# Per-tile staging of the DVE-transposed adjacency tiles: slots of `turned`, and what orders their reuse between DVE, ACT and Pool

A Trainium2 kernel in raw Bass, reviewed for correctness before it was run.

## The reference

~~~python
import numpy as np
import jax
import jax.numpy as jnp
def _softmax(x, axis=-1):
    return jax.nn.softmax(x, axis=axis)
def _gelu(x):
    return jax.nn.gelu(x, approximate=True)
def _silu(x):
    return jax.nn.silu(x)
def _sigmoid(x):
    return jax.nn.sigmoid(x)
def _layernorm(x, axis=-1, eps=1e-05):
    m = jnp.mean(x, axis=axis, keepdims=True)
    v = jnp.var(x, axis=axis, keepdims=True)
    return (x - m) / jnp.sqrt(v + eps)
def _scatter_add(tgt, idx, src, axis=0):
    return tgt.at[idx].add(src)
def _segment_sum(src, seg, n):
    return jax.ops.segment_sum(src, seg, n)
kernel_name = 'mk_adj_resnorm_d1_adj_r2_a5696c'
def setup_inputs(seed: int=0):
    np.random.seed(seed)
    _w = jnp.asarray
    def _rec_inputs():
        import jax
        import jax.numpy as jnp
        _gk = jax.random.key(seed)
        x = -0.0005207 + 1.001 * jax.random.normal(jax.random.fold_in(_gk, 1), (4096, 128), jnp.float32)
        _a = jax.random.bernoulli(jax.random.fold_in(_gk, 2), 0.000488281, (4096, 4096))
        _a = jnp.logical_or(_a, jnp.swapaxes(_a, -1, -2))
        _a = jnp.logical_or(_a, jnp.eye(4096, dtype=bool))
        _af = _a.astype(jnp.float32)
        _af = _af * jax.random.uniform(jax.random.fold_in(_gk, 3), (4096, 4096), jnp.float32, 0.05, 5.41998)
        adj = _af
        return (x, adj)
    x, adj = _rec_inputs()
    def _L0_gnn_setup():
        import jax, jax.numpy as jnp
        import numpy as np
        N = 4096
        C = 128
        key = jax.random.key(seed)
        k1, k2, k3 = jax.random.split(key, 3)
        x = jax.random.normal(k1, (N, C), dtype=jnp.float32)
        evals = jax.random.uniform(k2, (N,), dtype=jnp.float32)
        evecs = jax.random.normal(k3, (N, N), dtype=jnp.float32)
        t = jnp.ones((1,), dtype=jnp.float32)
        return {'x': x, 'evals': evals, 'evecs': evecs, 't': t}
    _L0_gnn_all = _L0_gnn_setup()
    _L0_gnn_in = {k: v for k, v in _L0_gnn_all.items() if k in ('evals', 't')}
    del _L0_gnn_all
    return {'x': x, 'adj': adj, 'L0_gnn_evals': _L0_gnn_in['evals'], 'L0_gnn_t': _L0_gnn_in['t']}
def reference(x, adj, L0_gnn_evals, L0_gnn_t):
    import jax
    import jax.numpy as jnp
    def _L0_gnn_ref(x, evals, evecs, t):
        import jax, jax.numpy as jnp
        import numpy as np
        N = 4096
        C = 128
        t_eff = jnp.clip(t[0], 1e-08, None)
        x_spec = jnp.einsum('nk,nc->kc', evecs, x)
        coefs = jnp.exp(-evals * t_eff)[:, None]
        out = jnp.einsum('nk,kc->nc', evecs, coefs * x_spec)
        return out
    x = _layernorm(x + _L0_gnn_ref(x, L0_gnn_evals, adj, L0_gnn_t), axis=-1)
    return x
_drawn_inputs = setup_inputs
def setup_inputs(seed=0):
    import zlib
    import numpy as np
    out = dict(_drawn_inputs(seed))
    spreads = {}
    factors = {}
    for name, (base, spread) in spreads.items():
        noise = np.random.default_rng([zlib.crc32(name.encode()), seed]).standard_normal(out[name].shape)
        drawn = base * np.exp(spread * noise) if base else spread * noise
        out[name] = jnp.asarray(drawn.astype(out[name].dtype))
    for name, factor in factors.items():
        out[name] = (out[name] * factor).astype(out[name].dtype)
    return out
~~~

## The kernel before

This version failed with a data race:

~~~text
RaceCondition: Single-core race (core 0)
WRITE(turned) without proper synchronization with prior op READ(turned) which is DVE instruction #65, but this WRITE is only synchronized with DVE instructions through #64.
Prior Instruction I-1977 : DVE TensorTensor wait:S[at_hi_ready]>=R[DVE_tmp_1974] out=[dt.float32r@at_lo_set:[[2048, 128], [1, 512]]] in=[dt.float32@turned_set:[[1024, 128], [1, 512]], dt.float32@at_hi_set:[[2048, 128], [1, 512]]] op=AluOpType.subtract  update:S[at_lo_ready_dve]++1
Current Instruction I-1978 : DVE StreamTranspose out=[dt.float32@turned_set:[[1024, 128], [1, 512]]] in=[dt.float32@again_set+64:[[4096, 128], [128, 16], [1, 32]]]  update:S[at_turned]++1
~~~

~~~python
from contextlib import ExitStack
import concourse.bass as bass
from concourse import mybir
F32 = mybir.dt.float32
F32R = mybir.dt.float32r
ALU = mybir.AluOpType
ACT = mybir.ActivationFunctionType
P = 128
Q = 32
W = 512
U = W // P
BUFFERS = 4
KEPT = 8
PASSING = 2
TURN = 16
EPS = 1e-5
T_MIN = 1e-8
def heat_layernorm(nc: bass.Bass, x: bass.AP, adj: bass.AP, evals: bass.AP, t: bass.AP, out: bass.AP):
    N, C = x.shape
    G = N // W
    B = N // W
    GROUPS = B * G
    TILES = GROUPS * U
    LAG = G + 1
    KT = N // P
    TURNS = (GROUPS - LAG) // TURN
    TT = TURN * U
    LEAD = LAG * U
    TAIL = TILES - LEAD
    assert C == P and N % W == 0 and TURN == 2 * G == 2 * KEPT and B % 2 == 0 and LAG % 2 == 1
    def rows(a, g):
        if g % 2 == 0:
            return a.rearrange("(g p u) c -> g p u c", p=P, u=U)[g]
        return a.rearrange("(g u p) c -> g p u c", p=P, u=U)[g]
    adj_by_quadrant = adj.rearrange("(g m r) k -> g r m k", r=Q, m=W // Q)
    with ExitStack() as ctx:
        def sb(name, shape, dt=F32):
            return ctx.enter_context(nc.sbuf_tensor(name, shape, dt))
        def sem(name):
            return ctx.enter_context(nc.semaphore(name))
        kept = sb("kept", [P, KEPT, U, W])
        passing = sb("passing", [P, PASSING, U, W])
        again = sb("again", [P, PASSING, W // Q, P])
        turned = sb("turned", [P, 2, W])
        x_hi = sb("x_hi", [P, G, U, C], F32R)
        x_lo = sb("x_lo", [P, G, U, C], F32R)
        acc = sb("acc", [P, G, W])
        a_hi = sb("a_hi", [P, BUFFERS, W], F32R)
        a_lo = sb("a_lo", [P, BUFFERS, W], F32R)
        at_hi = sb("at_hi", [P, BUFFERS, W], F32R)
        at_lo = sb("at_lo", [P, BUFFERS, W], F32R)
        y_sb = sb("y_sb", [P, 2, W])
        s_hi = sb("s_hi", [P, 2, 2, U, C], F32R)
        s_lo = sb("s_lo", [P, 2, 2, U, C], F32R)
        ident = sb("ident", [P, P])
        evals_sb = sb("evals_sb", [KT, 2, P])
        t_sb = sb("t_sb", [KT, 1])
        neg_t = sb("neg_t", [KT, 1])
        coef_rows = sb("coef_rows", [KT, 2, P])
        coef = sb("coef", [P, 2, KT])
        eps_sb = sb("eps_sb", [P, 1])
        stats = sb("stats", [P, U, 6])
        mean_var = sb("mean_var", [P, 2, U, 2])
        std = sb("std", [P, 2, U])
        rstd = sb("rstd", [P, 2, U])
        shift = sb("shift", [P, 2, U])
        y_ps = ctx.enter_context(nc.psum_tensor("y_ps", [P, 2, W], F32))
        o_ps = ctx.enter_context(nc.psum_tensor("o_ps", [P, 2, W], F32))
        at_ps = ctx.enter_context(nc.psum_tensor("at_ps", [P, U, W], F32))
        x_loaded = [sem(f"x_loaded{g}") for g in range(G)]
        kept_loaded = [sem(f"kept_loaded{k}") for k in range(KEPT)]
        passing_loaded = [sem(f"passing_loaded{k}") for k in range(PASSING)]
        again_loaded = [sem(f"again_loaded{k}") for k in range(PASSING)]
        spectrum_loaded = sem("spectrum_loaded")
        out_stored = sem("out_stored")
        ident_zeroed = sem("ident_zeroed")
        ident_ready = sem("ident_ready")
        t_ready = sem("t_ready")
        eps_ready = sem("eps_ready")
        coef_rows_ready = sem("coef_rows_ready")
        coef_transposed = sem("coef_transposed")
        coef_ready = sem("coef_ready")
        x_hi_ready = sem("x_hi_ready")
        x_lo_ready = sem("x_lo_ready")
        x_transposed = sem("x_transposed")
        a_hi_ready = sem("a_hi_ready")
        a_lo_ready_dve = sem("a_lo_ready_dve")
        a_lo_ready_pool = sem("a_lo_ready_pool")
        first_done = sem("first_done")
        at_transposed = sem("at_transposed")
        at_turned = sem("at_turned")
        at_hi_ready = sem("at_hi_ready")
        at_lo_ready_dve = sem("at_lo_ready_dve")
        at_lo_ready_pool = sem("at_lo_ready_pool")
        second_done = sem("second_done")
        acc_written = sem("acc_written")
        y_copied = sem("y_copied")
        y_transposed = sem("y_transposed")
        s_scaled = sem("s_scaled")
        s_hi_ready = sem("s_hi_ready")
        s_ready = sem("s_ready")
        rows_transposed = sem("rows_transposed")
        stats_ready = sem("stats_ready")
        mean_var_ready = sem("mean_var_ready")
        std_ready = sem("std_ready")
        rstd_ready = sem("rstd_ready")
        shift_ready = sem("shift_ready")
        rows_ready = sem("rows_ready")
        def adj_tile(n):
            i = n // U
            return kept[:, i // 2 % KEPT, n % U] if i % 2 == 0 else passing[:, i // 2 % PASSING, n % U]
        def own(m):
            return m // U // 2 * U + m % U + 1
        def odd(m):
            return m // U % 2 == 1
        def on_pool(m):
            return m >= TAIL and odd(m)
        def pool_count(m):
            return sum(on_pool(k) for k in range(TAIL, m + 1))
        def finished(i):
            return i - LAG - 1 - (GROUPS - G)
        def s_made(i):
            return [(i // G - 1, i % G)] if i % G < 2 and G <= i <= GROUPS + 1 else []
        out_rows = [kept[:, 0:2].rearrange("p k u w -> p (k u) w")[:, g] for g in range(G)]
        block = ctx.enter_context(nc.Block())
        @block.sync
        def _(sp):
            def load_kept(i, turn=0):
                sp.dma_start(kept[:, i // 2 % KEPT], rows(adj, i % G)[:, :, bass.ts(turn * 2 + i // G, W)]
                             ).then_inc(kept_loaded[i // 2 % KEPT], 16)
            def load_passing(i, turn=0):
                sp.dma_start(passing[:, i // 2 % PASSING], rows(adj, i % G)[:, :, bass.ts(turn * 2 + i // G, W)]
                             ).then_inc(passing_loaded[i // 2 % PASSING], 16)
            def load_again(j, turn=0):
                for b in range(U):
                    columns = bass.ds(turn * (2 * W) + (j // G * W + b * P), P)
                    sp.dma_start(again[b * Q:(b + 1) * Q, j // 2 % PASSING], adj_by_quadrant[j % G, :, :, columns]
                                 ).then_inc(again_loaded[j // 2 % PASSING], 16)
            def step(i, turn=0):
                j = i - LAG
                if i % 2 == 1:
                    if 0 <= j and i + 7 < GROUPS:
                        sp.wait_ge(at_transposed, turn * (TT // 2) + own(j * U + U - 1))
                        load_kept(i + 7, turn)
                    if i + 4 < GROUPS:
                        sp.wait_ge(first_done, turn * TT + (i + 1) * U)
                        load_passing(i + 4, turn)
                elif 0 <= j and j + 4 < GROUPS:
                    sp.wait_ge(at_turned, turn * (TT // 2) + own(j * U + U - 1))
                    load_again(j + 4, turn)
            for i in range(LAG + 6):
                if i < G:
                    sp.dma_start(acc[:, i].rearrange("p (u c) -> p u c", u=U), rows(x, i)).then_inc(x_loaded[i], 16)
                if i % 2 == 0:
                    load_kept(i)
                elif i < 4:
                    load_passing(i)
                elif i <= LAG + 2:
                    step(i - 4)
                if i == LAG + 1:
                    load_again(1)
                if i == LAG + 3:
                    load_again(3)
            with sp.Fori(0, TURNS) as turn:
                for i in range(LAG, LAG + TURN):
                    step(i, turn)
            for i in range(LAG + TURNS * TURN, GROUPS + LAG):
                step(i)
            for g in range(G):
                sp.wait_ge(rows_ready, U * (g + 1))
                sp.dma_start(rows(out, g), out_rows[g].rearrange("p (u c) -> p u c", u=U)).then_inc(out_stored, 16)
            sp.wait_ge(out_stored, 16 * G)
        @block.gpsimd
        def _(pool):
            pool.memset(ident[:], 0.0).then_inc(ident_zeroed, 1)
            pool.wait_ge(ident_zeroed, 1)
            pool.affine_select(out=ident[:], in_=ident[:], compare_op=ALU.not_equal, fill=1.0, base=0,
                               pattern=[[-1, P]], channel_multiplier=1).then_inc(ident_ready, 1)
            def split_low(n, turn=0):
                pool.wait_ge(a_hi_ready, turn * TT + (n + 1))
                pool.tensor_tensor(a_lo[:, n % BUFFERS], adj_tile(n), a_hi[:, n % BUFFERS].bitcast(F32),
                                   ALU.subtract).then_inc(a_lo_ready_pool, 1)
            with pool.Fori(0, TURNS) as turn:
                for n in range(LEAD, LEAD + TT):
                    split_low(n, turn)
            for n in range(LEAD + TURNS * TT, TILES):
                split_low(n)
            for m in range(TAIL, TILES):
                if on_pool(m):
                    pool.wait_ge(at_hi_ready, m + 1)
                    pool.tensor_tensor(at_lo[:, m % BUFFERS], turned[:, m % 2], at_hi[:, m % BUFFERS].bitcast(F32),
                                       ALU.subtract).then_inc(at_lo_ready_pool, 1)
        @block.scalar
        def _(act):
            act.dma_start(evals_sb[:, 0], evals.rearrange("(k p) -> k p", p=P)).then_inc(spectrum_loaded, 16)
            for b in range(B):
                act.dma_start(evals_sb[b * U:(b + 1) * U, 1].rearrange("k (b c) -> k b c", c=Q),
                              evals[b * W:(b + 1) * W].rearrange("(b k c) -> k b c", k=U, c=Q)
                              ).then_inc(spectrum_loaded, 16)
            act.dma_start(t_sb[:], t.rearrange("(a b) -> a b", a=1).to_broadcast([KT, 1])).then_inc(spectrum_loaded, 16)
            act.wait_ge(spectrum_loaded, 16 * (B + 2))
            act.wait_ge(t_ready, 1)
            act.activation(coef_rows[:], evals_sb[:], ACT.Exp, scale=neg_t[:]).then_inc(coef_rows_ready, 1)
            def split_high(n, turn=0):
                i = n // U
                if n % U == 0 and i % 2 == 0:
                    act.wait_ge(kept_loaded[i // 2 % KEPT], turn * 16 + 16 * (i // 2 // KEPT + 1))
                if n % U == 0 and i % 2 == 1:
                    act.wait_ge(passing_loaded[i // 2 % PASSING],
                                turn * (16 * TURN // 2 // PASSING) + 16 * (i // 2 // PASSING + 1))
                if n >= BUFFERS:
                    act.wait_ge(first_done, turn * TT + (n + 1 - BUFFERS))
                act.activation(a_hi[:, n % BUFFERS], adj_tile(n), ACT.Copy).then_inc(a_hi_ready, 1)
            def split_high_transposed(m, turn=0):
                if odd(m):
                    act.wait_ge(at_turned, turn * (TT // 2) + own(m))
                    act.wait_ge(second_done, turn * TT + (m + 1 - BUFFERS))
                    source = turned[:, m % 2]
                else:
                    act.wait_ge(at_transposed, turn * (TT // 2) + own(m))
                    source = at_ps[:, m % U]
                act.activation(at_hi[:, m % BUFFERS], source, ACT.Copy).then_inc(at_hi_ready, 1)
            def copy_y(b, turn=0):
                act.wait_ge(first_done, turn * TT + G * U * (b + 1))
                if b >= 1:
                    act.wait_ge(s_ready, turn * 4 + 2 * b)
                act.activation(y_sb[:, 0], y_ps[:, b % 2], ACT.Copy).then_inc(y_copied, 1)
                act.activation(y_sb[:, 1].rearrange("p (k b c) -> p k b c", k=U, c=Q),
                               y_ps[:, b % 2].rearrange("p (b k c) -> p k b c", k=U, c=Q), ACT.Copy).then_inc(y_copied, 1)
            def split_s_high(b, order, turn=0):
                act.wait_ge(s_scaled, turn * 4 + (2 * b + order + 1))
                if b >= 2:
                    act.wait_ge(second_done, turn * TT + G * U * (b - 1))
                act.activation(s_hi[:, b % 2, order], y_sb[:, order].rearrange("p (u c) -> p u c", u=U), ACT.Copy).then_inc(s_hi_ready, 1)
            def deviation(g):
                act.wait_ge(mean_var_ready, g + 1)
                if g >= 2:
                    act.wait_ge(rstd_ready, g - 1)
                act.activation(std[:, g % 2], mean_var[:, g % 2, :, 1], ACT.Sqrt, bias=eps_sb[:]).then_inc(std_ready, 1)
            def normalise(g):
                act.wait_ge(shift_ready, g + 1)
                for u in range(U):
                    act.activation(out_rows[g][:, u * C:(u + 1) * C], y_ps[:, g % 2, u * C:(u + 1) * C], ACT.Identity,
                                   scale=rstd[:, g % 2, u:u + 1], bias=shift[:, g % 2, u:u + 1]).then_inc(rows_ready, 1)
            def step(i, turn=0):
                j = i - LAG
                for u in range(U):
                    if i < GROUPS:
                        split_high(i * U + u, turn)
                    for b, order in s_made(i):
                        if order == 0 and u == 1:
                            copy_y(b, turn)
                    if j >= 0:
                        split_high_transposed(j * U + u, turn)
                    for b, order in s_made(i):
                        if u == 3:
                            split_s_high(b, order, turn)
                    if u == 1 and finished(i) >= 1:
                        deviation(finished(i) - 1)
                    if u == 3 and finished(i) >= 1:
                        normalise(finished(i) - 1)
            for g in range(G):
                act.wait_ge(x_loaded[g], 16)
                act.activation(x_hi[:, g], acc[:, g].rearrange("p (u c) -> p u c", u=U), ACT.Copy).then_inc(x_hi_ready, 1)
                step(g)
            step(G)
            with act.Fori(0, TURNS) as turn:
                for i in range(LAG, LAG + TURN):
                    step(i, turn)
            act.wait_ge(eps_ready, 1)
            for i in range(LAG + TURNS * TURN, GROUPS + LAG):
                step(i)
            deviation(G - 2)
            normalise(G - 2)
            deviation(G - 1)
            normalise(G - 1)
        @block.vector
        def _(dve):
            dve.memset(eps_sb[:], EPS).then_inc(eps_ready, 1)
            dve.wait_ge(spectrum_loaded, 16 * (B + 2))
            dve.tensor_scalar(neg_t[:], t_sb[:], T_MIN, -1.0, ALU.max, ALU.mult).then_inc(t_ready, 1)
            def split_low(n):
                dve.wait_ge(a_hi_ready, n + 1)
                dve.tensor_tensor(a_lo[:, n % BUFFERS], adj_tile(n), a_hi[:, n % BUFFERS].bitcast(F32),
                                  ALU.subtract).then_inc(a_lo_ready_dve, 1)
            def turn_tile(m, turn=0):
                j = m // U
                if m % U == 0:
                    dve.wait_ge(again_loaded[j // 2 % PASSING],
                                turn * (16 * U * TURN // 2 // PASSING) + 16 * U * (j // 2 // PASSING + 1))
                before = m - 2 if m % U >= 2 else m - 2 - U
                if on_pool(before):
                    dve.wait_ge(at_lo_ready_pool, pool_count(before))
                k = m % U
                dve.transpose(turned[:, m % 2].rearrange("p (m r) -> p m r", r=Q),
                              again[:, j // 2 % PASSING, :, k * Q:(k + 1) * Q]).then_inc(at_turned, 1)
            def split_low_transposed(m, turn=0):
                dve.wait_ge(at_hi_ready, turn * TT + (m + 1))
                dve.tensor_tensor(at_lo[:, m % BUFFERS], turned[:, m % 2] if odd(m) else at_ps[:, m % U],
                                  at_hi[:, m % BUFFERS].bitcast(F32), ALU.subtract).then_inc(at_lo_ready_dve, 1)
            def accumulate(j, turn=0):
                dve.wait_ge(second_done, turn * TT + U * (j + 1))
                dve.tensor_tensor(acc[:, j % G], o_ps[:, j % 2], acc[:, j % G], ALU.add).then_inc(acc_written, 1)
            def scale_s(b, order, turn=0):
                dve.wait_ge(y_transposed, turn * 4 + (2 * b + order + 1))
                c = coef[:, order, bass.ds(turn * (2 * U) + b * U, U)].unsqueeze(2).to_broadcast([P, U, C])
                dve.tensor_tensor(y_sb[:, order].rearrange("p (u c) -> p u c", u=U),
                                  y_ps[:, b % 2].rearrange("p (u c) -> p u c", u=U), c, ALU.mult).then_inc(s_scaled, 1)
            def split_s_low(b, order, turn=0):
                dve.wait_ge(s_hi_ready, turn * 4 + (2 * b + order + 1))
                dve.tensor_tensor(s_lo[:, b % 2, order], y_sb[:, order].rearrange("p (u c) -> p u c", u=U),
                                  s_hi[:, b % 2, order].bitcast(F32), ALU.subtract).then_inc(s_ready, 1)
            def statistics(g):
                dve.wait_ge(rows_transposed, g + 1)
                for u in range(U):
                    dve.bn_stats(stats[:, u], y_ps[:, g % 2, u * C:(u + 1) * C]).then_inc(stats_ready, 1)
                dve.wait_ge(stats_ready, U * (g + 1))
                if g >= 2:
                    dve.wait_ge(std_ready, g - 1)
                for u in range(U):
                    last = dve.bn_aggr(mean_var[:, g % 2, u], stats[:, u])
                last.then_inc(mean_var_ready, 1)
            def shift_and_scale(g):
                dve.wait_ge(std_ready, g + 1)
                if g >= 2:
                    dve.wait_ge(rows_ready, U * (g - 1))
                dve.reciprocal(rstd[:, g % 2], std[:, g % 2]).then_inc(rstd_ready, 1)
                dve.wait_ge(rstd_ready, g + 1)
                dve.scalar_tensor_tensor(shift[:, g % 2], mean_var[:, g % 2, :, 0], -1.0, rstd[:, g % 2],
                                         ALU.mult, ALU.mult).then_inc(shift_ready, 1)
            def step(i, turn=0):
                j = i - LAG
                for u in range(U):
                    m = j * U + u
                    for b, order in s_made(i):
                        if u == 2:
                            scale_s(b, order, turn)
                        if u == 3:
                            split_s_low(b, order, turn)
                    if u == 0 and finished(i) >= 1:
                        shift_and_scale(finished(i) - 1)
                    if u == 3 and finished(i) >= 0:
                        statistics(finished(i))
                    if j >= 0 and m + 2 < TILES and not on_pool(m + 2):
                        split_low_transposed(m + 2, turn)
                    if j >= 0 and m + 4 < TILES and odd(m + 4):
                        turn_tile(m + 4, turn)
                if j >= 0:
                    accumulate(j, turn)
            for g in range(G):
                dve.wait_ge(x_hi_ready, g + 1)
                dve.tensor_tensor(x_lo[:, g], acc[:, g].rearrange("p (u c) -> p u c", u=U),
                                  x_hi[:, g].bitcast(F32), ALU.subtract).then_inc(x_lo_ready, 1)
                for n in range(g * U, (g + 1) * U):
                    split_low(n)
                dve.wait_ge(x_transposed, g + 1)
                dve.wait_ge(x_lo_ready, g + 1)
                dve.tensor_copy(acc[:, g], at_ps[:, g % U]).then_inc(acc_written, 1)
                if g == 0:
                    dve.wait_ge(coef_transposed, 1)
                    dve.tensor_copy(coef[:].rearrange("p o k -> p (o k)"), o_ps[:, 0, 0:2 * KT]).then_inc(coef_ready, 1)
            for n in range(G * U, LEAD):
                split_low(n)
            dve.wait_ge(coef_ready, 1)
            step(G)
            split_low_transposed(0)
            split_low_transposed(1)
            with dve.Fori(0, TURNS) as turn:
                for i in range(LAG, LAG + TURN):
                    step(i, turn)
            for i in range(LAG + TURNS * TURN, GROUPS + LAG):
                step(i)
            shift_and_scale(G - 2)
            statistics(G - 1)
            shift_and_scale(G - 1)
        @block.tensor
        def _(pe):
            pe.wait_ge(ident_ready, 1)
            def transpose_tiles(m):
                for u in range(U):
                    last = pe.transpose(at_ps[:, m % U, u * P:(u + 1) * P],
                                        kept[:, m // U // 2 % KEPT, u, m % U * P:(m % U + 1) * P], ident[:])
                last.then_inc(at_transposed, 1)
            def first_product(n, turn=0):
                i, y = n // U, y_ps[:, n // U // G % 2]
                g, u = i % G, n % U
                first, end = g == 0 and u == 0, g == G - 1 and u == U - 1
                hi, lo = a_hi[:, n % BUFFERS], a_lo[:, n % BUFFERS]
                pe.wait_ge(a_hi_ready, turn * TT + (n + 1))
                if first and i // G >= 2:
                    pe.wait_ge(s_scaled, turn * 4 + 2 * (i // G - 1))
                pe.matmul(y, x_hi[:, g, u], hi, start=first, stop=False)
                pe.matmul(y, x_lo[:, g, u], hi, start=False, stop=False)
                if n < LEAD:
                    pe.wait_ge(a_lo_ready_dve, n + 1)
                else:
                    pe.wait_ge(a_lo_ready_pool, turn * TT + (n + 1 - LEAD))
                pe.matmul(y, x_hi[:, g, u], lo, start=False, stop=end).then_inc(first_done, 1)
            def second_product(m, turn=0):
                j, k, o = m // U, m % U, o_ps[:, m // U % 2]
                s_h, s_l = s_hi[:, j // G % 2, j % 2, k], s_lo[:, j // G % 2, j % 2, k]
                hi, lo = at_hi[:, m % BUFFERS], at_lo[:, m % BUFFERS]
                if k == 0:
                    if j % G < 2:
                        pe.wait_ge(s_ready, turn * 4 + (2 * (j // G) + j % G + 1))
                    pe.wait_ge(acc_written, turn * TURN + (G + j - 1))
                pe.wait_ge(at_hi_ready, turn * TT + (m + 1))
                pe.matmul(o, s_h, hi, start=k == 0, stop=False)
                pe.matmul(o, s_l, hi, start=False, stop=False)
                if on_pool(m):
                    pe.wait_ge(at_lo_ready_pool, pool_count(m))
                elif m >= TAIL:
                    pe.wait_ge(at_lo_ready_dve, m + 1 - pool_count(m))
                else:
                    pe.wait_ge(at_lo_ready_dve, turn * TT + (m + 1))
                pe.matmul(o, s_h, lo, start=False, stop=k == U - 1).then_inc(second_done, 1)
            def transpose_y(b, order, turn=0):
                pe.wait_ge(y_copied, turn * 4 + 2 * (b + 1))
                if order == 1:
                    pe.wait_ge(s_scaled, turn * 4 + (2 * b + 1))
                for k in range(U):
                    last = pe.transpose(y_ps[:, b % 2, k * C:(k + 1) * C], y_sb[:, order, k * P:(k + 1) * P], ident[:])
                last.then_inc(y_transposed, 1)
            def transpose_rows(g):
                pe.wait_ge(acc_written, GROUPS + g + 1)
                if g >= 2:
                    pe.wait_ge(rows_ready, U * (g - 1))
                for u in range(U):
                    last = pe.transpose(y_ps[:, g % 2, u * C:(u + 1) * C], acc[:, g, u * P:(u + 1) * P], ident[:])
                last.then_inc(rows_transposed, 1)
            def step(i, turn=0):
                j = i - LAG
                for u in range(U):
                    m = j * U + u
                    if j >= 0 and m + 3 < TILES and not odd(m + 3):
                        transpose_tiles(m + 3)
                    if i < GROUPS:
                        first_product(i * U + u, turn)
                    for b, order in s_made(i):
                        if u == 1:
                            transpose_y(b, order, turn)
                    if j >= 0:
                        second_product(m, turn)
                    if u == 1 and finished(i) >= 0:
                        transpose_rows(finished(i))
            for g in range(G):
                pe.wait_ge(x_loaded[g], 16)
                if g >= U:
                    pe.wait_ge(acc_written, g - U + 1)
                for u in range(U):
                    last = pe.transpose(at_ps[:, g % U, u * P:(u + 1) * P], acc[:, g, u * C:(u + 1) * C], ident[:])
                last.then_inc(x_transposed, 1)
                if g == 0:
                    pe.wait_ge(coef_rows_ready, 1)
                    for order in range(2):
                        last = pe.transpose(o_ps[:, 0, order * KT:(order + 1) * KT], coef_rows[:, order],
                                            ident[0:KT, 0:KT])
                    last.then_inc(coef_transposed, 1)
                pe.wait_ge(x_lo_ready, g + 1)
                step(g)
            step(G)
            pe.wait_ge(acc_written, G)
            for m in range(3):
                transpose_tiles(m)
            with pe.Fori(0, TURNS) as turn:
                for i in range(LAG, LAG + TURN):
                    step(i, turn)
            for i in range(LAG + TURNS * TURN, GROUPS + LAG):
                step(i)
            transpose_rows(G - 1)
def kernel(x, adj, L0_gnn_evals, L0_gnn_t):
    import numpy as np
    from concourse import bacc
    from concourse.bass_utils import run_bass_kernel_spmd
    nc = bacc.Bacc("TRN2", target_bir_lowering=False, num_devices=1)
    given = {"x": x, "adj": adj, "evals": L0_gnn_evals, "t": L0_gnn_t}
    arrays = {name: np.ascontiguousarray(a) for name, a in given.items()}
    ins = [nc.dram_tensor(name, a.shape, mybir.dt.from_np(a.dtype), kind="ExternalInput").ap()
           for name, a in arrays.items()]
    out = nc.dram_tensor("out", arrays["x"].shape, F32, kind="ExternalOutput").ap()
    heat_layernorm(nc, *ins, out)
    return run_bass_kernel_spmd(nc, [arrays], core_ids=[0]).results[0]["out"]
~~~

## The change

The kernel computes layernorm(x + A·diag(exp(-t·evals))·Aᵀx). The transposed adjacency for the second product comes from PE transposes for even groups and from DVE 32×32 transposes of a reloaded copy for odd groups. This version gives the DVE-transposed tiles one slot for each of a group's four tiles, indexed `m % U`. A slot then comes up for reuse only eight tiles later, when existing waits already order it, so the special wait on Pool before each transpose is dropped.

~~~diff
--- before.py
+++ after.py
@@ -40,9 +40,9 @@
             return ctx.enter_context(nc.semaphore(name))
         kept = sb("kept", [P, KEPT, U, W])
         passing = sb("passing", [P, PASSING, U, W])
         again = sb("again", [P, PASSING, W // Q, P])
-        turned = sb("turned", [P, 2, W])
+        turned = sb("turned", [P, U, W])
         x_hi = sb("x_hi", [P, G, U, C], F32R)
         x_lo = sb("x_lo", [P, G, U, C], F32R)
         acc = sb("acc", [P, G, W])
         a_hi = sb("a_hi", [P, BUFFERS, W], F32R)
@@ -187,9 +187,9 @@
                 split_low(n)
             for m in range(TAIL, TILES):
                 if on_pool(m):
                     pool.wait_ge(at_hi_ready, m + 1)
-                    pool.tensor_tensor(at_lo[:, m % BUFFERS], turned[:, m % 2], at_hi[:, m % BUFFERS].bitcast(F32),
+                    pool.tensor_tensor(at_lo[:, m % BUFFERS], turned[:, m % U], at_hi[:, m % BUFFERS].bitcast(F32),
                                        ALU.subtract).then_inc(at_lo_ready_pool, 1)
         @block.scalar
         def _(act):
             act.dma_start(evals_sb[:, 0], evals.rearrange("(k p) -> k p", p=P)).then_inc(spectrum_loaded, 16)
@@ -214,9 +214,9 @@
             def split_high_transposed(m, turn=0):
                 if odd(m):
                     act.wait_ge(at_turned, turn * (TT // 2) + own(m))
                     act.wait_ge(second_done, turn * TT + (m + 1 - BUFFERS))
-                    source = turned[:, m % 2]
+                    source = turned[:, m % U]
                 else:
                     act.wait_ge(at_transposed, turn * (TT // 2) + own(m))
                     source = at_ps[:, m % U]
                 act.activation(at_hi[:, m % BUFFERS], source, ACT.Copy).then_inc(at_hi_ready, 1)
@@ -287,17 +287,14 @@
                 j = m // U
                 if m % U == 0:
                     dve.wait_ge(again_loaded[j // 2 % PASSING],
                                 turn * (16 * U * TURN // 2 // PASSING) + 16 * U * (j // 2 // PASSING + 1))
-                before = m - 2 if m % U >= 2 else m - 2 - U
-                if on_pool(before):
-                    dve.wait_ge(at_lo_ready_pool, pool_count(before))
                 k = m % U
-                dve.transpose(turned[:, m % 2].rearrange("p (m r) -> p m r", r=Q),
+                dve.transpose(turned[:, m % U].rearrange("p (m r) -> p m r", r=Q),
                               again[:, j // 2 % PASSING, :, k * Q:(k + 1) * Q]).then_inc(at_turned, 1)
             def split_low_transposed(m, turn=0):
                 dve.wait_ge(at_hi_ready, turn * TT + (m + 1))
-                dve.tensor_tensor(at_lo[:, m % BUFFERS], turned[:, m % 2] if odd(m) else at_ps[:, m % U],
+                dve.tensor_tensor(at_lo[:, m % BUFFERS], turned[:, m % U] if odd(m) else at_ps[:, m % U],
                                   at_hi[:, m % BUFFERS].bitcast(F32), ALU.subtract).then_inc(at_lo_ready_dve, 1)
             def accumulate(j, turn=0):
                 dve.wait_ge(second_done, turn * TT + U * (j + 1))
                 dve.tensor_tensor(acc[:, j % G], o_ps[:, j % 2], acc[:, j % G], ALU.add).then_inc(acc_written, 1)
~~~

## The check

The check is the build for the chip, then a run in the instruction-level simulator with its race detector on. The run must end, and the outputs must be finite and agree with the reference within bounds. The ways it can end:

A. it passes
B. a data race: two accesses to the same memory (SBUF, PSUM or DRAM) that nothing orders, a PSUM bank conflict among them
C. a semaphore race: a wait that different increments can meet, or an increment or clear that is not ordered with a wait and can change what the wait sees
D. deadlock or hang: instructions wait on each other for ever, whether the build finds the cycle, the simulator stops, or the run times out
E. NaN or inf turns up in an output or on the way
F. wrong values: finite, but they differ from the reference by more than the check allows
G. a read of memory that was never written or still holds another tile's data, or an access out of bounds
H. the build refuses the kernel: no space, an operand or instruction that the hardware rules do not allow, or a check of the builder such as low-precision accumulation
I. the chip stops the program with an error

## The review, before the run

Constants: G=8, GROUPS=64, TILES=256, LAG=9, TURNS=3, TT=64, LEAD=36, TAIL=220. The loops cover i=9..56 and the unrolled tail covers i=57..72.

**`turned`, the place changed.** The old fault was `split_low_transposed(4)` followed directly by `turn_tile(6)` on the same slot. Now `turn_tile(m+4)` overwrites the slot of tile m-4, whose readers are ACT (`at_hi`) and DVE or Pool (`at_lo`).
- Just before it, DVE runs `split_low_transposed(m+2)`, which waits `at_hi_ready >= m+3`.
- If tile m+2 is odd, ACT waited `second_done >= m-1`. If it is even, ACT waited on a PE transpose issued after `second_product(m-2)`.
- Either way PE has waited for `at_lo` through tile m-2. That covers the read of m-4 by semaphores, even on the same engine.
- Example: `turn_tile(12)` follows the split of tile 10. PE transposed tile 10 after `second_product(6)`, so the read of tile 4 is ordered.

**Removed Pool wait, the least trusted place.** Pool owns `at_lo` of groups 55, 57, 59, 61 and 63.
- `turn_tile(228)` reuses Pool's tile 220. The split of 226 depends on PE's transpose of 226, after `second_product(222)` and `pool_count(222)=3`.
- `turn_tile(229)` follows the split of 227, hence `second_product(223)` and count 4.
- For 230 and 231 DVE skips its split, but count 4 already covers tiles 222 and 223.
- The pattern repeats every eight tiles through group 63. For group 55, the split of 219 implies `second_product(215)`.

**Read after write on `turned`.** ACT waits `at_turned >= own(m)`; DVE and Pool wait `at_hi_ready`. Safe.

**`at_hi`, `at_lo`, `at_ps`.** An even `at_hi` has no `second_done` wait, but `transpose_tiles(m)` follows `second_product(m-4)` in PE order. `at_ps` reuse is eight tiles apart and covered by PE's own waits. Safe.

**`again`.** SP waits `at_turned` for all four tiles of group j before `load_again(j+4)`, which uses the same slot. The wait of 64 per load, 256 per turn, matches four DMAs of 16. For j=57: 15 loads in slot 0, 960. Safe.

**`kept`, `passing`.** `load_kept(i+7)` is group j+16 in the same slot, after group j's transposes. `load_passing(i+4)` waits for the occupant i's first products. Safe.

**`y_ps`, `y_sb`, `s_hi`.** `split_s_high` for in-turn b=0 or 1 lacks an explicit wait in later turns. The b=2, order 0 wait at i=24 covers the first; ACT's `second_done >= 92` at effective i=32 covers the second. `s_scaled` gates each new block's first product into a reused `y_ps` bank.

**`o_ps`, `acc`.** `acc_written >= G+j-1` means accumulate(j-2) is done. Accesses by two engines to one PSUM bank are ordered throughout.

**Statistics tail.** `transpose_rows(g)` waits GROUPS+g+1 = 65+g, which is accumulate(56+g). Reuse of `stats`, `mean_var`, `std`, `rstd` and `shift` is ordered. `out_rows` uses kept slots 0 and 1, last occupied by groups 48 and 50.

**Deadlock.** DVE step i needs ACT step i+1, u=0 and 1. ACT first needs `scale_s`, which precedes the split in DVE's u=2. Pool finishes `split_low(255)` during i=63, before tile 220 is needed at i=64. No cycle found.

**Layout.** `again[bq*32+r, m, k*32+c]` becomes `turned[bq*32+c, m*32+r]`, spectral index bq*128+k*32+c. This matches the order-1 `y_sb`, `evals_sb` and natural odd-group rows. The hi/lo split keeps three products.

**Space.** PSUM takes exactly eight banks. SBUF is 204 KiB of large buffers plus about 3 KiB, roughly 212,064 bytes. The Trainium skill's SBUF page gives about 208 KiB usable (212,992), so under 1 KiB remains. This is the main residual risk.

Chances: A 81%, B 6%, C 1%, D 2%, E 1%, F 3%, G 1%, H 5%, I 0%.
Forecast: A

## The result

The version passed the check.

## Why

The earlier run decides where to look. Its tool text names a DVE subtract that reads slot 0 of `turned`, followed by a DVE transpose that writes slot 0. The transpose's input `again_set+64` is `k * Q` with k = 2, and the subtract's output is `at_lo` slot 0. So the transpose of tile 2 of an odd group could overwrite what the split of a tile with `m % U` = 0 was still reading. With two slots these are neighbours in `step`: `split_low_transposed(m + 2)` and then `turn_tile(m + 4)`, with no wait on that split between them. The old `on_pool(before)` wait covered only the tiles that Pool reads.

**Reuse of `turned`.** The declaration is now `turned = sb("turned", [P, U, W])` and the slot is `m % U`. Only odd groups use it, so the earlier user of a slot is tile m - 8. Tiles of group j+1 are turned in step j. Before that, at the end of step j-1, DVE ran `accumulate(j-1)`, which waits `second_done` up to U·j, and so for all of group j-1. Each of those second products had already waited for `at_hi_ready` and for the matching `at_lo` semaphore. ACT's read and the DVE or Pool read of the old tile are therefore all finished. The review's longer chain through `at_hi_ready` gives the same answer.

**The dropped Pool wait.** Take tiles 228 to 231, which reuse the slots of 220 to 223. `accumulate(55)` waits `second_done >= 224`. PE reaches that count only after `second_product(223)` waited `pool_count(223)` = 4. For 228 and 229 the dropped wait asked for counts 3 and 4, so nothing more. For 230 and 231 it asked for counts 5 and 6, which cover Pool's reads of 228 and 229; with four slots those tiles no longer share the slot, so these counts are not needed. With two slots the earlier user was tile m - 2, or m - 6 for the first two tiles of a group. For m - 2 this argument fails.

**The slot index.** It stands in four places: the transpose, ACT's `source`, DVE's split and Pool's split. All four now say `m % U`. Had Pool kept `m % 2`, tiles with `m % U` of 2 and 3 would have subtracted from another tile's slot (not run).

**`at_hi` and `at_lo`.** Even tiles have no direct wait on `second_done`. They rest on PE order: `transpose_tiles(m + 3)` is issued after `second_product(m - 1)`, which is the product that reads the slot about to be refilled. Moving that transpose one tile earlier, to `m + 4`, would put it before the product that reads the same slot. `at_hi` could then be overwritten too soon (not run).

**Space.** The change adds 4,096 bytes per partition. The tensors sum to 211,980 bytes before any padding, and the build accepted them. Eight slots would add another 8,192 and exceed the 212,992 the review counted as usable (not run).

The evidence has limits. The slots and the dropped wait were changed together, so no run shows either alone. That the Pool wait is redundant is read from the code. Whether two slots with a DVE wait on `at_lo_ready_dve` would pass is not run. The error against the reference is not printed, so the numerical margin is unknown.

## On a chip

The Trainium skill's page "ScalarE: Activation LUTs" gives Sqrt a loose error budget and measures Exp and Sqrt as not fp32-exact, so the numerical margin of `std` and `coef_rows` on a chip is open. How a chip rounds the float32r copies behind the hi/lo split is shown by nothing above. No chip run is shown.

## The review in hindsight

The forecast was right. The deciding step was "Now `turn_tile(m+4)` overwrites the slot of tile m-4", followed by a search for a semaphore chain that covers the old tile's readers even on the same engine. That is the property the earlier run lacked.

The review then treated the removed Pool wait as the least trusted place and counted tiles 228 to 231, with `pool_count` values of 3 and 4. Its numbers hold.

The proof could have been shorter. `accumulate(j-1)` runs on DVE before any tile of group j+1 is turned, and it waits `second_done` for all of group j-1. That single line covers ACT, DVE and Pool, odd and even cases alike. The review reached the same end by splitting cases over which group tile m+2 lies in. This is a longer route, with no error found in it.

Its doubt about space was fair, since under 1 KiB was left by its count. The build settled it.

## What to carry to other kernels

Program order on one engine did not satisfy the race detector: a DVE write needed a semaphore path back to the earlier DVE read of the same slot. When slots are added to cure this, find the new earlier user of each slot and the wait that already covers all its readers on every engine. Then check that every place that indexes the buffer uses the new slot count, and that the larger buffer still fits. The Trainium skill's page "VectorE: DVE Perf Modes" measures the related case on trn2, a same-engine read after write that comes back stale without a semaphore.
